# A change to a kernel

A Trainium2 kernel in raw Bass. Each change is traced through the code before it is run; then its result is given, and at the end why.

## The inputs

From the reference program:

~~~python
kernel_name = 'mk_adaln_d1_jaxref_r8_27b5dc'
~~~

The reference program's inputs, by name, type and shape:

~~~text
L0_attn_x: float32 [2, 2048, 256]
L0_attn_Wq: float32 [256, 256]
L0_attn_bq: float32 [256]
L0_attn_Wk: float32 [256, 256]
L0_attn_bk: float32 [256]
L0_attn_Wv: float32 [256, 256]
L0_attn_bv: float32 [256]
L0_attn_Wg: float32 [256, 256]
L0_attn_bg: float32 [256]
L0_attn_Wo: float32 [256, 256]
L0_attn_bo: float32 [256]
L0_ffn_W_up: float32 [1024, 256]
L0_ffn_W_gate: float32 [1024, 256]
L0_ffn_W_down: float32 [256, 1024]
L0_c: float32 [2, 256]
L0_wmod: float32 [256, 1536]
~~~

## The kernel

This version passes the check below. Parts that the changes do not touch are left out, as marked.

~~~python
import numpy as np
import concourse.bass as bass
from concourse import mybir
from contextlib import ExitStack
F32 = mybir.dt.float32
F16 = mybir.dt.float16
ALU = mybir.AluOpType
ACT = mybir.ActivationFunctionType
P = 128
B, T, D = 2, 2048, 256
H = 16
DK = D // H
CS = 64
E = 1024
DC = D // P
EC = E // P
TILES = 2
GT = TILES * P
CH = GT // CS
GROUPS = B * T // GT
FIRST = 5
ABS_CUTS = 2
WARM_UP = 12
PAIRS = EC // 2
HH = P // DK
VW = P + HH
LN_EPS = 1e-5
Q_EPS = 1e-8
DEN_EPS = 1e-6
S_N = 2.0 ** 5
S_W = 2.0 ** 10
S_O = 2.0 ** 4
S_H = 2.0 ** -7
S_QKVG = S_N * S_W
S_Y = S_O * S_W
# ... lines 36 to 50 left out
def block_kernel(nc, x, w_attn, w_out, b_attn, b_out, w_up, w_gate, w_down, c_t, w_mod,
                 rope_t, mask_t, ident_t, batch_t, out):
    ctx = ExitStack()
    with ctx:
        def sb(name, shape, dt=F32):
            return ctx.enter_context(nc.sbuf_tensor(name, shape, dt))
        def sem(name):
            return ctx.enter_context(nc.semaphore(name))
# ... lines 59 to 65 left out
        wa32 = sb("wa32", [P, DC, 4 * D])
        wo32 = sb("wo32", [P, DC, D])
        wf32 = sb("wf32", [P, 3, DC * E])
# ... lines 69 to 74 left out
        ca_scale = sb("ca_scale", [P, DC, B])
        cb_scale = sb("cb_scale", [P, DC, B])
        sb_shift = sb("sb_shift", [P, DC, B])
        gates = sb("gates", [B, 2 * D])
# ... lines 79 to 82 left out
        wa_hi = sb("wa_hi", [P, B, DC, 4 * D], F16)
# ... lines 84 to 92 left out
        thr = sb("thr", [P, 2, 3])
# ... lines 94 to 136 left out
        below = [hid_hi[:, 1].rearrange("p e t -> p (e t)"), hid_lo[:, 1].rearrange("p e t -> p (e t)")]
        abs_junk = hid[:, 0:2].rearrange("p a b c -> p (a b c)")
        bank = [ctx.enter_context(nc.psum_tensor(f"bank{i}", [P, 512], F32)) for i in range(8)]
# ... lines 140 to 166 left out
        abs_made, abs_added, scale_sum, scale_made, thr_made = [
            sem(n) for n in ("abs_made", "abs_added", "scale_sum", "scale_made", "thr_made")]
        below_made, ternary_made, gb_made = sem("below_made"), sem("ternary_made"), sem("gb_made")
# ... lines 170 to 193 left out
        out_v = out.rearrange("b (g s p) d -> b g p s d", s=TILES, p=P)
        def need(eng, semaphore, value):
            if not isinstance(value, int) or value > 0:
                eng.wait_ge(semaphore, value)
        def on(i, g):
            return not isinstance(i, int) or 0 <= g < GROUPS
        def upto(i, g):
            return 2 * i + g + 1 if not isinstance(i, int) else max(0, min(g + 1, GROUPS))
        def steps(eng, step):
            for t in range(-1, FIRST):
                step(0, t)
            with eng.Fori(0, (GROUPS - 1 - FIRST) // 2) as i:
                step(i, FIRST)
                step(i, FIRST + 1)
            for t in range(GROUPS - 1, GROUPS + 3):
                step(0, t)
        @block.sync
        def _(sp):
            def load_x(i, g):
                need(sp, ln_done[0], TILES * upto(i, g - 2))
                sp.dma_start(x_in[:, g % 2], x_v[g % 2, i + g // 2]).then_inc(x_loaded[g % 2], 16)
            def load_rope(i, g):
                need(sp, rope_multiplied, TILES * upto(i, g - 2))
                sp.dma_start(rope[:, g % 2], rope_t[i + g // 2].rearrange("p (s c) -> p s c", s=TILES))\
                  .then_inc(rope_loaded[g % 2], 16)
# ... lines 219 to 222 left out
            sp.dma_start(ident[:], ident_t).then_inc(s_ident, 16)
            sp.dma_start(wa32[:], w_attn.rearrange("(c p) n -> p c n", p=P)).then_inc(s_wa, 16)
            sp.dma_start(ba[:], b_attn).then_inc(s_ba, 16)
            load_rope(0, 0)
# ... lines 227 to 231 left out
            sp.dma_start(bo_rows[:], b_out.broadcast_to([P, D])).then_inc(s_wo, 16)
            sp.dma_start(wf32[:, 0].rearrange("p (c e) -> p c e", c=DC), w_up.rearrange("(c p) e -> p c e", p=P)).then_inc(s_wf[0], 16)
            sp.dma_start(wf32[:, 1].rearrange("p (c e) -> p c e", c=DC), w_gate.rearrange("(c p) e -> p c e", p=P)).then_inc(s_wf[1], 16)
            sp.dma_start(wf32[:, 2].rearrange("p (e d) -> p e d", e=EC), w_down.rearrange("(e p) d -> p e d", p=P)).then_inc(s_wf[2], 16)
            def step(i, k):
                if on(i, k + 1) and k >= 1:
                    load_x(i, k + 1)
                if on(i, k + 1) and k >= 0:
                    load_rope(i, k + 1)
                if on(i, k):
                    need(sp, x1_made, upto(i, k - 2))
                    sp.dma_start(x_res[:, k % 2], x_v[k % 2, i + k // 2]).then_inc(xr_loaded[k % 2], 16)
                if on(i, k - 3):
                    d = k - 3
                    sp.wait_ge(out_made, upto(i, d))
                    sp.dma_start(out_v[d % 2, i + d // 2], out_sb[:, d % 2]).then_inc(stored[d % 2], 16)
            steps(sp, step)
            for p in range(2):
                sp.wait_ge(stored[p], 16 * (GROUPS // 2))
        @block.gpsimd
        def _(pool):
            nc.gpsimd.memset(ones[:], 1.0).then_inc(const_made, 1)
            nc.gpsimd.memset(mean_mat[:], 1.0 / (D * E)).then_inc(const_made, 1)
            nc.gpsimd.memset(minus_half[:], -0.5).then_inc(const_made, 1)
            nc.gpsimd.memset(pick_a[:], 0.0).then_inc(picks_zeroed, 1)
            nc.gpsimd.memset(pick_o[:], 0.0).then_inc(picks_zeroed, 1)
            nc.gpsimd.memset(state[:, :, CH - 1], 0.0).then_inc(const_made, 1)
            nc.gpsimd.memset(v_ext[:, :, :, :, P:VW], 1.0).then_inc(const_made, 1)
            pool.wait_ge(picks_zeroed, 2)
            pool.wait_ge(const_made, 5)
            n = 0
            for b in range(B):
                for pick, value, rows in ((pick_a, S_N, (32 * b, 64 + 32 * b)), (pick_o, 2 * S_O, (64 * b, 64 * b + 32))):
                    for row in rows:
                        need(pool, picks_made, n)
                        nc.gpsimd.memset(pick[row:row + 1, b, :], value).then_inc(picks_made, 1)
                        n += 1
            pool.wait_ge(picks_made, n)
            def inverse_std(i, g, which):
                pool.wait_ge(ln_var[which], upto(i, g))
                nc.gpsimd.tensor_tensor(rstd[:, which], var_s[:, which], minus_half[:], ALU.pow)\
                  .then_inc(ln_rstd[which], 1)
            def less(m):
                pool.wait_ge(thr_made, 4)
                need(pool, ternary_made, m - 1)
                nc.gpsimd.tensor_scalar(below[m % 2], wf32[:, m], thr[:, 1, m:m + 1], None, ALU.is_lt).then_inc(below_made, 1)
            def setup(place):
                if place == "output weights":
                    pool.wait_ge(s_wo, 32)
                    for b in range(B):
                        pool.wait_ge(ga_spread, b + 1)
                        nc.gpsimd.tensor_tensor(wo_scaled[b], wo32[:], ga_rows[:, b:b + 1].broadcast_to([P, DC, D]), ALU.mult)\
                          .then_inc(wo_scl, 1)
                if place == "output split":
                    for b in range(B):
                        pool.wait_ge(wo_hi_made, b + 1)
                        nc.gpsimd.tensor_tensor(wo_lo[:, b], wo_scaled[b], wo_hi[:, b], ALU.subtract).then_inc(wo_lo_made, 1)
            def step(i, k):
                nxt, pr, at, ff, dn = k + 1, k, k - 1, k - 2, k - 3
                def add_state(c):
                    pool.wait_ge(kv_masked, CH * (upto(i, at) - 1) + c + 1)
                    nc.gpsimd.tensor_tensor(state[:, at % 2, c], state[:, at % 2, CH - 1], kv_m[:, c], ALU.add)\
                      .then_inc(state_made, 1)
                def add_rope(s):
                    pool.wait_ge(rope_multiplied, TILES * (upto(i, pr) - 1) + s + 1)
                    nc.gpsimd.tensor_tensor(rot[:, s], rot[:, s], neg[:, s], ALU.add).then_inc(rope_added, 1)
                def split_hidden(f, p):
                    pool.wait_ge(hid_hi_made, PAIRS * (upto(i, f) - 1) + p + 1)
                    nc.gpsimd.tensor_tensor(hid_lo[:, f % 2, 2 * p:2 * p + 2], hid[:, p],
                                            hid_hi[:, f % 2, 2 * p:2 * p + 2], ALU.subtract).then_inc(hid_lo_made, 1)
                def divide(s):
                    pool.wait_ge(num_gated, TILES * (upto(i, at) - 1) + s + 1)
                    nc.gpsimd.tensor_tensor(o[:, s].rearrange("p (h e) -> p h e", h=H),
                                            gated[:, s].rearrange("p (h e) -> p h e", h=H),
                                            rden[:, s].unsqueeze(2).broadcast_to([P, H, DK]), ALU.mult)\
                      .then_inc(o_made, 1)
                if on(i, at):
                    add_state(0)
                if k == 1:
                    setup("output weights")
                if on(i, dn):
                    split_hidden(dn, PAIRS - 1)
                if k == 0:
                    inverse_std(i, nxt, 0)
                if on(i, pr):
                    add_rope(0)
                if on(i, at):
                    add_state(1)
                    add_state(2)
                    add_state(3)
                if on(i, pr):
                    add_rope(1)
                if k == 1:
                    setup("output split")
                    less(0)
                    less(1)
                if k == 2:
                    less(2)
                if on(i, nxt) and k != 0:
                    inverse_std(i, nxt, 0)
                if on(i, dn):
                    pool.wait_ge(y2_gated, upto(i, dn))
                    need(pool, stored[dn % 2], 16 * (i + dn // 2))
                    nc.gpsimd.tensor_tensor(out_sb[:, dn % 2], y2g[:], x1[:, dn % 2], ALU.add).then_inc(out_made, 1)
                if on(i, at):
                    divide(0)
                    divide(1)
                if on(i, ff):
                    split_hidden(ff, 0)
                    split_hidden(ff, 1)
                    split_hidden(ff, 2)
                if on(i, at):
                    inverse_std(i, at, 1)
            steps(pool, step)
        @block.scalar
        def _(act):
            act.wait_ge(s_c, 16)
            nc.scalar.activation(c_th[:], c_sb[:], ACT.Tanh, scale=0.5).then_inc(c_tanh, 1)
            def sum_abs(m):
                act.wait_ge(s_wf[m], 16)
                width = DC * E // ABS_CUTS
                for q in range(ABS_CUTS):
                    need(act, abs_made, ABS_CUTS * m + q)
                    nc.scalar.activation(abs_junk[:, 0:width], wf32[:, m, width * q:width * (q + 1)], ACT.Abs,
                                         accum_out=abs_sums[:, m, q:q + 1]).then_inc(abs_made, 1)
            def setup(place):
                if place == "norm turned":
                    act.wait_ge(ca_made, 1)
                    act.wait_ge(s_wa, 16)
                    for c in range(DC):
                        nc.scalar.activation(wa_hi[:, 0, c], wa32[:, c], ACT.Copy, scale=ca_scale[:, c, 0:1])\
                          .then_inc(wa_hi_made, 1)
                    for half in range(2):
                        act.wait_ge(bias_sum, half + 1)
                        nc.scalar.activation(bias_a[:, 512 * half:512 * (half + 1)], bank[half][:], ACT.Copy, scale=S_W)\
                          .then_inc(bias_hi, 1)
                    for c in range(DC):
                        nc.scalar.activation(wa_hi[:, 1, c], wa32[:, c], ACT.Copy, scale=ca_scale[:, c, 1:2])\
                          .then_inc(wa_hi_made, 1)
                if place == "first exp":
                    sum_abs(0)
                if place == "sums":
                    sum_abs(1)
                    sum_abs(2)
                if place == "output weights":
                    for b in range(B):
                        act.wait_ge(gates_spread, b + 1)
                        nc.scalar.activation(ga_rows[:, b], ps_gates[b][:, 0:D], ACT.Copy, scale=0.25 * S_W).then_inc(ga_spread, 1)
                if place == "output split":
                    for b in range(B):
                        act.wait_ge(wo_scl, b + 1)
                        nc.scalar.activation(wo_hi[:, b], wo_scaled[b], ACT.Copy).then_inc(wo_hi_made, 1)
                    act.wait_ge(bo_scl, 2)
                    nc.scalar.activation(bias_o[:], bo_scaled[:], ACT.Copy).then_inc(bo_hi_made, 1)
                if place == "down gates":
                    act.wait_ge(thr_made, 5)
                    for b in range(B):
                        nc.scalar.activation(gb_scaled[:, b], ps_gates[b][:, D:2 * D], ACT.Copy, scale=prod3[:, 1:2]).then_inc(gb_made, 1)
            def step(i, k):
                nxt, pr, at, ff, dn = k + 1, k, k - 1, k - 2, k - 3
                def keys_exp(s):
                    act.wait_ge(neg_made, TILES * (upto(i, pr) - 1) + s + 1)
                    nc.scalar.activation(neg[:, s], neg[:, s], ACT.Exp).then_inc(exp_made, 1)
                def values_and_gate(s):
                    n = TILES * (upto(i, pr) - 1) + s + 1
                    act.wait_ge(vg_projected, n)
                    nc.scalar.activation(v_ext[:, pr % 2, s, :, 0:P],
                                         ps_vg[:, 0:D].rearrange("p (h v) -> p h v", h=2), ACT.Copy,
                                         scale=S_O / S_QKVG).then_inc(v_copied, 1)
                    nc.scalar.activation(gate_t[:, pr % 2, s], ps_vg[:, D:2 * D], ACT.Tanh,
                                         scale=0.5 / S_QKVG).then_inc(gate_made, 1)
                def tanh_up(p):
                    n = PAIRS * (upto(i, ff) - 1) + p + 1
                    act.wait_ge(up_made, n)
                    need(act, hid_lo_made, n - PAIRS)
                    nc.scalar.activation(hid[:, p], ps_up[p % 2], ACT.Tanh, scale=tanh_scale[:, 0:1])\
                      .then_inc(tanh_made, 1)
                def hidden_high(f, p):
                    act.wait_ge(hid_made, PAIRS * (upto(i, f) - 1) + p + 1)
                    nc.scalar.activation(hid_hi[:, f % 2, 2 * p:2 * p + 2], hid[:, p], ACT.Copy)\
                      .then_inc(hid_hi_made, 1)
                if on(i, at):
                    act.wait_ge(q_turned, upto(i, at))
                    nc.scalar.activation(q_t[:], ps_tr, ACT.Copy).then_inc(q_copied, 1)
                if on(i, dn):
                    hidden_high(dn, PAIRS - 1)
                if k == 1:
                    setup("output weights")
                if on(i, pr):
                    keys_exp(0)
                    if k < 3:
                        values_and_gate(0)
                if k == 0:
                    setup("first exp")
                if k == 1:
                    setup("down gates")
                if on(i, ff):
                    act.wait_ge(n2_turned, upto(i, ff))
                    for c in range(DC):
                        nc.scalar.activation(h2[:, c], ps_tr[:, c], ACT.Identity,
                                             scale=cb_scale[:, c, ff % 2:ff % 2 + 1],
                                             bias=sb_shift[:, c, ff % 2:ff % 2 + 1]).then_inc(h2_made, 1)
                    act.wait_ge(h2_made, DC * upto(i, ff))
                    nc.scalar.activation(h2_hi[:], h2[:], ACT.Copy).then_inc(h2_hi_made, 1)
                if on(i, pr):
                    keys_exp(1)
                if on(i, ff):
                    tanh_up(0)
# ... lines 440 to 444 left out
                if k == 1:
                    setup("output split")
                if on(i, ff):
                    hidden_high(ff, 0)
                    tanh_up(1)
                if on(i, at):
                    act.wait_ge(o_turned, upto(i, at))
                    nc.scalar.activation(o_hi[:], ps_tr, ACT.Copy).then_inc(o_hi_made, 1)
                if on(i, ff):
                    hidden_high(ff, 1)
                if on(i, pr) and k >= 3:
                    values_and_gate(1)
                if on(i, ff):
                    tanh_up(2)
                    hidden_high(ff, 2)
                if on(i, nxt):
                    act.wait_ge(n1_turned, upto(i, nxt))
                    nc.scalar.activation(n1_hi[:], ps_tr, ACT.Copy).then_inc(n1_hi_made, 1)
                if k == -1:
                    setup("norm turned")
                if k == 0:
                    setup("sums")
                if on(i, ff):
                    tanh_up(3)
            steps(act, step)
        @block.vector
        def _(dve):
            dve.wait_ge(c_tanh, 1)
            nc.vector.scalar_tensor_tensor(silu_c[:], c_th[:], 1.0, c_sb[:], ALU.add, ALU.mult).then_inc(silu_made, 1)
            def weights_low(b, c):
                dve.wait_ge(wa_hi_made, DC * b + c + 1)
                nc.vector.scalar_tensor_tensor(wa_lo[:, b, c], wa32[:, c], ca_scale[:, c, b:b + 1], wa_hi[:, b, c],
                                               ALU.mult, ALU.subtract).then_inc(wa_lo_made, 1)
            def ternary(m):
                dve.wait_ge(below_made, m + 1)
                nc.vector.scalar_tensor_tensor(w3[:, m], wf32[:, m], thr[:, 0, m:m + 1], below[m % 2],
                                               ALU.is_gt, ALU.subtract).then_inc(ternary_made, 1)
            def setup(place):
                if place == "normalised":
                    dve.wait_ge(mod_cols, 1)
                    nc.vector.tensor_scalar(shift[:, :, :, 0:2], ps_mod[:, :, :, 0:2], 0.5, None, ALU.mult).then_inc(shift_made, 1)
                    dve.wait_ge(shift_made, 1)
                    nc.vector.tensor_scalar(ca_scale[:], shift[:, :, :, 1], 1.0, S_W, ALU.add, ALU.mult).then_inc(ca_made, 1)
                    for b in range(B):
                        nc.vector.tensor_copy(sa_rows[:, :, :, b], shift[:, :, b, 0:1].unsqueeze(3)
                                              .broadcast_to([P, DC, 2, 32])).then_inc(sa_made, 1)
                if place == "norm split":
                    dve.wait_ge(ca_made, 1)
                    dve.wait_ge(s_wa, 16)
                    for c in range(DC):
                        weights_low(0, c)
                if place == "bias":
                    for half in range(2):
                        cols = slice(512 * half, 512 * (half + 1))
                        dve.wait_ge(bias_hi, half + 1)
                        nc.vector.scalar_tensor_tensor(bias_a[64:P, cols], bank[half][64:P, :], S_W, bias_a[64:P, cols],
                                                       ALU.mult, ALU.subtract).then_inc(bias_lo, 1)
                if place == "first rotated":
                    dve.wait_ge(gate_rows, 1)
                    nc.vector.tensor_scalar(gate_sign[:], bank[3][0:B, :], 0.0, 2.0, ALU.is_ge, ALU.mult).then_inc(gates_part, 1)
                    dve.wait_ge(gates_part, 1)
                    nc.vector.scalar_tensor_tensor(gate_abs[:], gate_sign[:], 1.0, bank[3][0:B, :], ALU.subtract, ALU.mult)\
                      .then_inc(gates_part, 1)
                    dve.wait_ge(gates_part, 2)
                    nc.vector.tensor_scalar(gate_sign[:], gate_sign[:], 1.0, None, ALU.subtract).then_inc(gates_part, 1)
                    dve.wait_ge(gates_part, 3)
                    nc.vector.scalar_tensor_tensor(gates[:], gate_abs[:], 0.5, gate_sign[:], ALU.max, ALU.mult).then_inc(gates_made, 1)
                if place == "second columns":
                    dve.wait_ge(mod_cols, 2)
                    nc.vector.tensor_scalar(cb_scale[:], ps_mod[:, :, :, 3], 0.5, 1.0, ALU.mult, ALU.add).then_inc(second_made, 1)
                    nc.vector.tensor_scalar(sb_shift[:], ps_mod[:, :, :, 2], 0.5 * S_N, None, ALU.mult).then_inc(second_made, 1)
                if place == "output bias":
                    dve.wait_ge(ga_spread, B)
                    dve.wait_ge(s_wo, 32)
                    for b in range(B):
                        r = slice(64 * b, 64 * b + 64)
                        nc.vector.tensor_tensor(bo_scaled[r], bo_rows[r], ga_rows[r, b], ALU.mult).then_inc(bo_scl, 1)
                if place == "output bias low":
                    dve.wait_ge(bo_hi_made, 1)
                    for b in range(B):
                        r = slice(64 * b + 32, 64 * b + 64)
                        nc.vector.tensor_tensor(bias_o[r], bo_scaled[r], bias_o[r], ALU.subtract).then_inc(bo_lo_made, 1)
                if place == "sums":
                    dve.wait_ge(abs_made, 3 * ABS_CUTS)
                    nc.vector.tensor_reduce(scale3[:], abs_sums[:], axis=mybir.AxisListType.X, op=ALU.add).then_inc(abs_added, 1)
                    dve.wait_ge(s_mask, 16)
                if place == "scales":
                    dve.wait_ge(scale_sum, 1)
                    nc.vector.tensor_scalar(scale3[:], bank[0][:, 0:3], Q_EPS, None, ALU.add).then_inc(scale_made, 1)
                    dve.wait_ge(scale_made, 1)
                    nc.vector.tensor_scalar(thr[:, 0], scale3[:], 0.5, None, ALU.mult).then_inc(thr_made, 1)
                    nc.vector.tensor_scalar(thr[:, 1], scale3[:], -0.5, None, ALU.mult).then_inc(thr_made, 1)
                    nc.vector.tensor_scalar(tanh_scale[:], scale3[:, 0:1], 0.5 / S_N, None, ALU.mult).then_inc(thr_made, 1)
                    nc.vector.tensor_tensor(prod3[:, 0:1], scale3[:, 0:1], scale3[:, 1:2], ALU.mult).then_inc(thr_made, 1)
                    dve.wait_ge(thr_made, 4)
                    nc.vector.scalar_tensor_tensor(prod3[:, 1:2], prod3[:, 0:1], 0.25 / S_H, scale3[:, 2:3],
                                                   ALU.mult, ALU.mult).then_inc(thr_made, 1)
            def tile_stats(i, g, which, src):
                for s in range(TILES):
                    nc.vector.bn_stats(stats[:, which, s], src[:, s]).then_inc(ln_stats[which], 1)
            def mean_var(i, g, which):
                for s in range(TILES):
                    nc.vector.bn_aggr(mv[:, which, s], stats[:, which, s]).then_inc(ln_mv[which], 1)
                dve.wait_ge(ln_mv[which], TILES * upto(i, g))
                nc.vector.tensor_scalar(var_s[:, which], mv[:, which, :, 1], LN_EPS, S_N ** -2, ALU.add, ALU.mult)\
                  .then_inc(ln_var[which], 1)
            def normalise(i, g, which, src, dst):
                dve.wait_ge(ln_rstd[which], upto(i, g))
                for s in range(TILES):
                    nc.vector.tensor_scalar(dst[:, s], src[:, s], mv[:, which, s, 0:1], rstd[:, which, s:s + 1],
                                            ALU.subtract, ALU.mult).then_inc(ln_done[which], 1)
            def step(i, k):
                nxt, pr, at, ff, dn = k + 1, k, k - 1, k - 2, k - 3
                def mask_state(c):
                    dve.wait_ge(kv_summed, CH * (upto(i, at) - 1) + c + 1)
                    nc.vector.tensor_tensor(kv_m[:, c], ps_kv, mask[:], ALU.mult).then_inc(kv_masked, 1)
                def rotate(s):
                    dve.wait_ge(qk_projected, TILES * (upto(i, pr) - 1) + s + 1)
                    if s == 0:
                        dve.wait_ge(rope_loaded[pr % 2], 16 * (i + pr // 2 + 1))
                    heads = ps_qk[:, :].rearrange("p (h f) -> p h f", f=DK)
                    pairs = ps_qk[:, :].rearrange("p (h f u) -> p h f u", f=DK // 2, u=2)
                    nc.vector.tensor_tensor(rot[:, s].rearrange("p (h f) -> p h f", f=DK), heads,
                                            rope[:, pr % 2, s, 0:DK].unsqueeze(1).broadcast_to([P, 2 * H, DK]), ALU.mult)
                    nc.vector.tensor_tensor(neg[:, s].rearrange("p (h f u) -> p h f u", f=DK // 2, u=2), pairs[:, :, :, ::-1],
                                            rope[:, pr % 2, s, DK:2 * DK].rearrange("p (f u) -> p f u", u=2).unsqueeze(1)
                                            .broadcast_to([P, 2 * H, DK // 2, 2]), ALU.mult).then_inc(rope_multiplied, 1)
                def negative(s):
                    n = TILES * (upto(i, pr) - 1) + s + 1
                    dve.wait_ge(rope_added, n)
                    nc.vector.tensor_scalar(neg[:, s], rot[:, s], 0.0, None, ALU.min).then_inc(neg_made, 1)
                def elu_one(s):
                    n = TILES * (upto(i, pr) - 1) + s + 1
                    dve.wait_ge(exp_made, n)
                    nc.vector.scalar_tensor_tensor(qk[:, pr % 2, s], rot[:, s], 0.0, neg[:, s], ALU.max, ALU.add)\
                      .then_inc(qk_made, 1)
                def silu_gate(f, p):
                    n = PAIRS * (upto(i, f) - 1) + p + 1
                    dve.wait_ge(gate_up_made, n)
                    dve.wait_ge(tanh_made, n)
                    nc.vector.scalar_tensor_tensor(hid[:, p], hid[:, p], 1.0, ps_gate[p % 2], ALU.add, ALU.mult)\
                      .then_inc(hid_part, 1)
                    dve.wait_ge(hid_part, n)
                    nc.vector.scalar_tensor_tensor(hid[:, p], hid[:, p], S_H / S_N ** 2, ps_up[p % 2], ALU.mult, ALU.mult)\
                      .then_inc(hid_made, 1)
                def gate_num(s):
                    n = TILES * (upto(i, at) - 1) + s + 1
                    dve.wait_ge(num_made, n)
                    nc.vector.tensor_scalar(den[:, s].rearrange("p (h e) -> p h e", h=2), ps_num[s][:, :, P:VW],
                                            DEN_EPS, None, ALU.add).then_inc(den_made, 1)
                    nc.vector.scalar_tensor_tensor(gated[:, s].rearrange("p (h e) -> p h e", h=2),
                                                   gate_t[:, at % 2, s].rearrange("p (h e) -> p h e", h=2), 1.0,
                                                   ps_num[s][:, :, 0:P], ALU.add, ALU.mult)
                    dve.wait_ge(den_made, n)
                    nc.vector.reciprocal(rden[:, s], den[:, s]).then_inc(num_gated, 1)
                if on(i, dn):
                    silu_gate(dn, PAIRS - 1)
                if on(i, at):
                    mask_state(0)
                if k == 1:
                    setup("sums")
                if on(i, ff):
                    normalise(i, ff, 1, x1[:, ff % 2], n2)
                if on(i, pr):
                    rotate(0)
                if k == 0:
                    weights_low(1, 0)
                if on(i, at):
                    mask_state(1)
                if on(i, pr):
                    negative(0)
                if on(i, at):
                    mask_state(2)
                if on(i, pr):
                    elu_one(0)
                if on(i, nxt) and k != 0:
                    dve.wait_ge(x_loaded[nxt % 2], 16 * (i + nxt // 2 + 1))
                    tile_stats(i, nxt, 0, x_in[:, nxt % 2])
                    dve.wait_ge(ln_stats[0], TILES * upto(i, nxt))
                if on(i, at):
                    mask_state(3)
                if on(i, pr):
                    rotate(1)
                if k == 0:
                    weights_low(1, 1)
                if k == 1:
                    setup("scales")
                    setup("output bias")
                if on(i, nxt) and k != 0:
                    mean_var(i, nxt, 0)
                if on(i, ff):
                    dve.wait_ge(h2_hi_made, upto(i, ff))
                    nc.vector.tensor_tensor(h2_lo[:], h2[:], h2_hi[:], ALU.subtract).then_inc(h2_lo_made, 1)
                if on(i, dn):
                    dve.wait_ge(y2_made, upto(i, dn))
                    need(dve, out_made, upto(i, dn) - 1)
                    nc.vector.tensor_tensor(y2g[:], ps_y2, gb_scaled[:, dn % 2:dn % 2 + 1].broadcast_to([P, TILES, D]),
                                            ALU.mult).then_inc(y2_gated, 1)
                if on(i, at):
# ... lines 644 to 646 left out
                if k == 0:
                    setup("second columns")
                if on(i, at):
                    gate_num(1)
                if k == -1:
                    setup("normalised")
                if on(i, nxt) and k != 0:
                    normalise(i, nxt, 0, x_in[:, nxt % 2], n1)
                if on(i, ff):
                    silu_gate(ff, 0)
                if on(i, pr):
                    elu_one(1)
                if k == 1:
                    setup("output bias low")
                    ternary(0)
                if on(i, ff):
                    silu_gate(ff, 1)
                if on(i, at):
                    dve.wait_ge(o_hi_made, upto(i, at))
                    nc.vector.tensor_tensor(o_lo[:], ps_tr, o_hi[:], ALU.subtract).then_inc(o_lo_made, 1)
                if on(i, ff):
                    silu_gate(ff, 2)
                if on(i, at):
                    dve.wait_ge(y_made, upto(i, at))
                    dve.wait_ge(xr_loaded[at % 2], 16 * (i + at // 2 + 1))
                    need(dve, out_made, upto(i, at) - 2)
                    nc.vector.scalar_tensor_tensor(x1[:, at % 2], ps_y, 1.0 / S_Y, x_res[:, at % 2], ALU.mult, ALU.add)\
                      .then_inc(x1_made, 1)
                    dve.wait_ge(x1_made, upto(i, at))
                    tile_stats(i, at, 1, x1[:, at % 2])
                    dve.wait_ge(ln_stats[1], TILES * upto(i, at))
                if on(i, nxt):
                    dve.wait_ge(n1_hi_made, upto(i, nxt))
                    nc.vector.tensor_tensor(n1_lo[:], ps_tr, n1_hi[:], ALU.subtract).then_inc(n1_lo_made, 1)
                if k == -1:
                    setup("norm split")
                    dve.wait_ge(x_loaded[1], 16)
                    tile_stats(i, 1, 0, x_in[:, 1])
                    dve.wait_ge(ln_stats[0], 2 * TILES)
                    mean_var(i, 1, 0)
                    setup("bias")
                    normalise(i, 1, 0, x_in[:, 1], n1)
                if k == 0:
                    setup("first rotated")
                if k == 1:
                    ternary(1)
                if k == 2:
                    ternary(2)
                if on(i, at):
                    mean_var(i, at, 1)
            steps(dve, step)
        @block.tensor
        def _(pe):
            def mod_columns(kinds):
                for c in range(DC):
                    for n, which in kinds:
                        for kk in range(DC):
                            col = which * D + c * P
                            last = nc.tensor.matmul(ps_mod[:, c, :, n], wmod[:, kk, col:col + P], silu_c[:, kk],
                                                    start=kk == 0, stop=kk == DC - 1)
                last.then_inc(mod_cols, 1)
            def setup(place):
                if place == "norm made":
                    pe.wait_ge(s_wmod_a, 16)
                    pe.wait_ge(silu_made, 1)
                    mod_columns(((0, 0), (1, 1)))
                if place == "norm turned":
                    pe.wait_ge(sa_made, B)
                    pe.wait_ge(s_wa, 16)
                    pe.wait_ge(s_ba, 16)
                    pe.wait_ge(const_made, 5)
                    for half in range(2):
                        cols = slice(512 * half, 512 * (half + 1))
                        for c in range(DC):
                            nc.tensor.matmul(bank[half][:], sa_rows[:, c].rearrange("p a b n -> p (a b n)"),
                                             wa32[:, c, cols], start=c == 0, stop=False)
                        nc.tensor.matmul(bank[half][:], ones[:], ba[:, cols], start=False, stop=True).then_inc(bias_sum, 1)
                    pe.wait_ge(picks_made, 4 * B)
                if place == "first projected":
                    pe.wait_ge(s_wmod_b, 16)
                    for kk in range(DC):
                        rhs = wmod[:, kk].rearrange("p (n d) -> p n d", n=6)[:, 2::3, :]
                        last = nc.tensor.matmul(bank[3][0:B, :].rearrange("p (n d) -> p n d", n=2), silu_c[:, kk], rhs,
                                                start=kk == 0, stop=kk == DC - 1)
                    last.then_inc(gate_rows, 1)
                if place == "first values":
                    pe.wait_ge(shift_made, 1)
                    mod_columns(((2, 3), (3, 4)))
                if place == "gates":
                    pe.wait_ge(gates_made, 1)
                    pe.wait_ge(s_batch, 16)
                    for b in range(B):
                        nc.tensor.matmul(ps_gates[b][:], batch_rows[:, b], gates[:], start=True, stop=True).then_inc(gates_spread, 1)
                if place == "mean":
                    pe.wait_ge(abs_added, 1)
                    nc.tensor.matmul(bank[0][:, 0:3], mean_mat[:], scale3[:], start=True, stop=True).then_inc(scale_sum, 1)
                if place == "before output":
                    pe.wait_ge(wo_lo_made, B)
                    pe.wait_ge(bo_lo_made, 2)
                if place == "before up":
                    pe.wait_ge(ternary_made, 2)
                    pe.wait_ge(gb_made, B)
                if place == "before down":
                    pe.wait_ge(ternary_made, 3)
            pe.wait_ge(const_made, 2)
            for _ in range(WARM_UP):
                nc.tensor.matmul(bank[6][:, 0:P], mean_mat[:], mean_mat[:], start=True, stop=True)
            def turn(src):
                for s in range(TILES):
                    for c in range(DC):
                        last = nc.tensor.transpose(ps_tr[:, c, s * P:(s + 1) * P], src[:, s, c * P:(c + 1) * P], ident[:])
                return last
            def step(i, k):
                nxt, pr, at, ff, dn = k + 1, k, k - 1, k - 2, k - 3
                def project(s, cols, dst, b, sig, first):
                    toks = slice(s * P, (s + 1) * P)
                    if first:
                        pe.wait_ge(wa_lo_made, DC * (b + 1))
                    for c in range(DC):
                        nc.tensor.matmul(dst[:], n1_hi[:, c, toks], wa_hi[:, b, c, cols], start=c == 0, stop=False)
                        nc.tensor.matmul(dst[:], n1_hi[:, c, toks], wa_lo[:, b, c, cols], start=False, stop=False)
                        nc.tensor.matmul(dst[:], n1_lo[:, c, toks], wa_hi[:, b, c, cols], start=False, stop=False)
                    if first:
                        pe.wait_ge(bias_lo, 2)
                    nc.tensor.matmul(dst[:], pick_a[:, b], bias_a[:, cols], start=False, stop=True).then_inc(sig, 1)
                def project_qk(s):
                    if s == 0:
                        need(pe, x1_made, upto(i, pr - 2))
                        pe.wait_ge(n1_lo_made, upto(i, pr))
                    else:
                        pe.wait_ge(rope_multiplied, TILES * (upto(i, pr) - 1) + 1)
                    project(s, slice(0, 2 * D), ps_qk, pr % 2, qk_projected, s == 0 and k in (0, 1))
                def project_vg(s):
                    if s == 0:
                        if k < 3:
                            need(pe, gate_made, TILES * upto(i, pr - 1))
                        else:
                            need(pe, y2_gated, upto(i, dn))
                    else:
                        pe.wait_ge(gate_made, TILES * (upto(i, pr) - 1) + 1)
                    project(s, slice(2 * D, 4 * D), ps_vg, pr % 2, vg_projected, False)
                def sum_kv(c):
                    s, r = c // 2, slice(CS * (c % 2), CS * (c % 2 + 1))
                    if c == 0:
                        need(pe, num_gated, TILES * (upto(i, at) - 1) - 1)
                        if k == 1:
                            pe.wait_ge(second_made, 2)
                        pe.wait_ge(v_copied, TILES * upto(i, at))
                    else:
                        pe.wait_ge(kv_masked, CH * (upto(i, at) - 1) + c)
                    for h in range(2):
                        last = nc.tensor.matmul(ps_kv[:, h], qk[r, at % 2, s, D + h * P:D + (h + 1) * P],
                                                v_ext[r, at % 2, s, h], start=c == 0 and h == 0, stop=c == CH - 1,
                                                skip_group_check=True)
                    last.then_inc(kv_summed, 1)
                def numerator(s):
# ... lines 803 to 805 left out
                    else:
                        need(pe, rope_multiplied, TILES * upto(i, pr))
                    pe.wait_ge(state_made, CH * (upto(i, at) - 1) + 2 * s + 2)
                    for c in (2 * s, 2 * s + 1):
# ... lines 810 to 814 left out
                def up_gate(p):
                    n = PAIRS * (upto(i, ff) - 1) + p + 1
                    if p == 0:
                        pe.wait_ge(h2_lo_made, upto(i, ff))
                    need(pe, hid_made, n - 2)
                    for dst, w, sig in ((ps_up[p % 2], w_up3, up_made), (ps_gate[p % 2], w_gate3, gate_up_made)):
                        for e in range(2):
                            ee = slice((2 * p + e) * P, (2 * p + e + 1) * P)
                            for c in range(DC):
                                nc.tensor.matmul(dst[:, e], w[:, c, ee], h2_hi[:, c], start=c == 0, stop=False)
                                last = nc.tensor.matmul(dst[:, e], w[:, c, ee], h2_lo[:, c], start=False, stop=c == DC - 1)
                        last.then_inc(sig, 1)
                def down(s):
                    if s == 0:
                        pe.wait_ge(hid_lo_made, PAIRS * upto(i, dn) - 1)
                        need(pe, gate_made, TILES * upto(i, pr - 1))
                    toks = slice(s * P, (s + 1) * P)
                    for e in range(EC):
                        if s == 0 and e == EC - 2:
                            pe.wait_ge(hid_lo_made, PAIRS * upto(i, dn))
                        nc.tensor.matmul(ps_y2[:, s], hid_hi[:, dn % 2, e, toks], w_down3[:, e], start=e == 0, stop=False)
                        last = nc.tensor.matmul(ps_y2[:, s], hid_lo[:, dn % 2, e, toks], w_down3[:, e],
                                                start=False, stop=e == EC - 1)
                    if s == TILES - 1:
                        last.then_inc(y2_made, 1)
                if on(i, at):
                    pe.wait_ge(qk_made, TILES * upto(i, at))
                    need(pe, n1_lo_made, upto(i, pr))
                    turn(qk[:, at % 2]).then_inc(q_turned, 1)
                    sum_kv(0)
                if k == 1:
                    setup("gates")
                if on(i, pr):
                    project_qk(0)
                if k == 0:
                    setup("first projected")
                if k == 3:
                    setup("before down")
                if on(i, at):
                    sum_kv(1)
                if on(i, dn):
                    down(0)
                elif k in (0, 1, 2):
                    project_vg(0)
                if k == 0:
                    setup("first values")
                if on(i, at):
                    sum_kv(2)
                if on(i, pr):
                    project_qk(1)
                if on(i, at):
                    sum_kv(3)
                if k == 1:
                    setup("mean")
                if on(i, ff):
                    pe.wait_ge(ln_done[1], TILES * upto(i, ff))
                    need(pe, q_copied, upto(i, at))
                    turn(n2).then_inc(n2_turned, 1)
                if on(i, dn):
                    down(1)
                elif k in (0, 1, 2):
                    project_vg(1)
                if on(i, at):
                    numerator(0)
                    numerator(1)
                if k == 2:
                    setup("before up")
                if on(i, ff):
                    up_gate(0)
# ... lines 884 to 887 left out
                if on(i, at):
                    pe.wait_ge(o_made, TILES * upto(i, at))
                    need(pe, h2_made, DC * upto(i, ff))
                    turn(o).then_inc(o_turned, 1)
                if on(i, pr) and k >= 3:
# ... lines 893 to 895 left out
                if k == 1:
                    setup("before output")
                if on(i, at):
                    pe.wait_ge(o_lo_made, upto(i, at))
# ... lines 900 to 905 left out
                            nc.tensor.matmul(ps_y[:, s], o_lo[:, c, toks], wo_hi[:, at % 2, c], start=False, stop=False)
                        last = nc.tensor.matmul(ps_y[:, s], pick_o[:, at % 2], bias_o[:], start=False, stop=True)
                    last.then_inc(y_made, 1)
                if k == -1:
                    setup("norm made")
                    pe.wait_ge(s_ident, 16)
                if on(i, nxt):
                    pe.wait_ge(ln_done[0], TILES * upto(i, nxt))
                    need(pe, o_lo_made, upto(i, at))
                    turn(n1).then_inc(n1_turned, 1)
                if k == -1:
                    setup("norm turned")
                if on(i, ff):
                    up_gate(3)
            steps(pe, step)
def kernel(**inputs):
    import concourse.bacc as bacc
    from concourse.bass_utils import run_bass_kernel_spmd
    a = {k.replace("L0_", ""): np.asarray(v) for k, v in inputs.items()}
    rope, mask, ident = constants()
    arrays = {
        "x": a["attn_x"],
        "w_attn": np.concatenate([a[f"attn_W{n}"].T for n in "qkvg"], 1),
        "w_out": a["attn_Wo"].T,
        "b_attn": np.concatenate([a[f"attn_b{n}"] for n in "qkvg"])[None],
        "b_out": a["attn_bo"][None],
        "w_up": a["ffn_W_up"].T,
        "w_gate": a["ffn_W_gate"].T,
# ... lines 934 to 938 left out
        "ident_t": ident,
        "batch_t": np.repeat(np.eye(B, dtype=np.float32)[:, :, None], P, 2),
    }
    arrays = {k: np.ascontiguousarray(v) for k, v in arrays.items()}
    nc = bacc.Bacc("TRN2", target_bir_lowering=False, num_devices=1)
    args = [nc.dram_tensor(f"in_{k}", v.shape, F32, kind="ExternalInput").ap() for k, v in arrays.items()]
    out = nc.dram_tensor("block_out", (B, T, D), F32, kind="ExternalOutput").ap()
# ... lines 946 to 949 left out
~~~

## The check

Each version is built for the chip and then run in the instruction-level simulator with its race detector on. The run must end, and the outputs must be finite and agree with the reference within bounds. A version can fail by a data race, a semaphore race, a deadlock, NaN or inf, wrong values, a read of memory that it has not written, or a refusal by the build. The simulator fills memory that was never written with NaN and refuses most reads of bytes that still belong to an earlier tile.

## Change 1, to the kernel above

~~~diff
--- before.py
+++ after.py
@@ -271,10 +271,6 @@
                 pool.wait_ge(ln_var[which], upto(i, g))
                 nc.gpsimd.tensor_tensor(rstd[:, which], var_s[:, which], minus_half[:], ALU.pow)\
                   .then_inc(ln_rstd[which], 1)
-            def less(m):
-                pool.wait_ge(thr_made, 4)
-                need(pool, ternary_made, m - 1)
-                nc.gpsimd.tensor_scalar(below[m % 2], wf32[:, m], thr[:, 1, m:m + 1], None, ALU.is_lt).then_inc(below_made, 1)
             def setup(place):
                 if place == "output weights":
                     pool.wait_ge(s_wo, 32)
@@ -307,14 +303,14 @@
                       .then_inc(o_made, 1)
                 if on(i, at):
                     add_state(0)
-                if k == 1:
-                    setup("output weights")
                 if on(i, dn):
                     split_hidden(dn, PAIRS - 1)
                 if k == 0:
                     inverse_std(i, nxt, 0)
                 if on(i, pr):
                     add_rope(0)
+                if k == 1:
+                    setup("output weights")
                 if on(i, at):
                     add_state(1)
                     add_state(2)
@@ -323,10 +319,6 @@
                     add_rope(1)
                 if k == 1:
                     setup("output split")
-                    less(0)
-                    less(1)
-                if k == 2:
-                    less(2)
                 if on(i, nxt) and k != 0:
                     inverse_std(i, nxt, 0)
                 if on(i, dn):
@@ -365,13 +357,12 @@
                         act.wait_ge(bias_sum, half + 1)
                         nc.scalar.activation(bias_a[:, 512 * half:512 * (half + 1)], bank[half][:], ACT.Copy, scale=S_W)\
                           .then_inc(bias_hi, 1)
-                    for c in range(DC):
-                        nc.scalar.activation(wa_hi[:, 1, c], wa32[:, c], ACT.Copy, scale=ca_scale[:, c, 1:2])\
+                        nc.scalar.activation(wa_hi[:, 1, half], wa32[:, half], ACT.Copy, scale=ca_scale[:, half, 1:2])\
                           .then_inc(wa_hi_made, 1)
                 if place == "first exp":
                     sum_abs(0)
+                    sum_abs(1)
                 if place == "sums":
-                    sum_abs(1)
                     sum_abs(2)
                 if place == "output weights":
                     for b in range(B):
@@ -415,10 +406,9 @@
                     nc.scalar.activation(q_t[:], ps_tr, ACT.Copy).then_inc(q_copied, 1)
                 if on(i, dn):
                     hidden_high(dn, PAIRS - 1)
-                if k == 1:
-                    setup("output weights")
                 if on(i, pr):
                     keys_exp(0)
+                if on(i, pr):
                     if k < 3:
                         values_and_gate(0)
                 if k == 0:
@@ -463,6 +453,7 @@
                 if k == -1:
                     setup("norm turned")
                 if k == 0:
+                    setup("output weights")
                     setup("sums")
                 if on(i, ff):
                     tanh_up(3)
@@ -475,6 +466,10 @@
                 dve.wait_ge(wa_hi_made, DC * b + c + 1)
                 nc.vector.scalar_tensor_tensor(wa_lo[:, b, c], wa32[:, c], ca_scale[:, c, b:b + 1], wa_hi[:, b, c],
                                                ALU.mult, ALU.subtract).then_inc(wa_lo_made, 1)
+            def less(m):
+                dve.wait_ge(thr_made, 4)
+                need(dve, ternary_made, m - 1)
+                nc.vector.tensor_scalar(below[m % 2], wf32[:, m], thr[:, 1, m:m + 1], None, ALU.is_lt).then_inc(below_made, 1)
             def ternary(m):
                 dve.wait_ge(below_made, m + 1)
                 nc.vector.scalar_tensor_tensor(w3[:, m], wf32[:, m], thr[:, 0, m:m + 1], below[m % 2],
@@ -499,12 +494,15 @@
                         dve.wait_ge(bias_hi, half + 1)
                         nc.vector.scalar_tensor_tensor(bias_a[64:P, cols], bank[half][64:P, :], S_W, bias_a[64:P, cols],
                                                        ALU.mult, ALU.subtract).then_inc(bias_lo, 1)
-                if place == "first rotated":
+                        if half == 0:
+                            weights_low(1, 0)
+                if place == "gate rows":
                     dve.wait_ge(gate_rows, 1)
                     nc.vector.tensor_scalar(gate_sign[:], bank[3][0:B, :], 0.0, 2.0, ALU.is_ge, ALU.mult).then_inc(gates_part, 1)
                     dve.wait_ge(gates_part, 1)
                     nc.vector.scalar_tensor_tensor(gate_abs[:], gate_sign[:], 1.0, bank[3][0:B, :], ALU.subtract, ALU.mult)\
                       .then_inc(gates_part, 1)
+                if place == "gate rows sign":
                     dve.wait_ge(gates_part, 2)
                     nc.vector.tensor_scalar(gate_sign[:], gate_sign[:], 1.0, None, ALU.subtract).then_inc(gates_part, 1)
                     dve.wait_ge(gates_part, 3)
@@ -608,15 +606,21 @@
                 if on(i, pr):
                     rotate(0)
                 if k == 0:
-                    weights_low(1, 0)
+                    weights_low(1, 1)
+                if k == 1:
+                    setup("scales")
                 if on(i, at):
                     mask_state(1)
                 if on(i, pr):
                     negative(0)
+                if k == 1:
+                    less(0)
                 if on(i, at):
                     mask_state(2)
                 if on(i, pr):
                     elu_one(0)
+                if k == 0:
+                    setup("gate rows")
                 if on(i, nxt) and k != 0:
                     dve.wait_ge(x_loaded[nxt % 2], 16 * (i + nxt // 2 + 1))
                     tile_stats(i, nxt, 0, x_in[:, nxt % 2])
@@ -626,9 +630,9 @@
                 if on(i, pr):
                     rotate(1)
                 if k == 0:
-                    weights_low(1, 1)
-                if k == 1:
-                    setup("scales")
+                    setup("gate rows sign")
+                if k == 1:
+                    ternary(0)
                     setup("output bias")
                 if on(i, nxt) and k != 0:
                     mean_var(i, nxt, 0)
@@ -658,12 +662,16 @@
                     elu_one(1)
                 if k == 1:
                     setup("output bias low")
-                    ternary(0)
+                    less(1)
+                if k == 2:
+                    less(2)
                 if on(i, ff):
                     silu_gate(ff, 1)
                 if on(i, at):
                     dve.wait_ge(o_hi_made, upto(i, at))
                     nc.vector.tensor_tensor(o_lo[:], ps_tr, o_hi[:], ALU.subtract).then_inc(o_lo_made, 1)
+                if k == 1:
+                    ternary(1)
                 if on(i, ff):
                     silu_gate(ff, 2)
                 if on(i, at):
@@ -686,10 +694,6 @@
                     mean_var(i, 1, 0)
                     setup("bias")
                     normalise(i, 1, 0, x_in[:, 1], n1)
-                if k == 0:
-                    setup("first rotated")
-                if k == 1:
-                    ternary(1)
                 if k == 2:
                     ternary(2)
                 if on(i, at):
@@ -842,12 +846,12 @@
                     need(pe, n1_lo_made, upto(i, pr))
                     turn(qk[:, at % 2]).then_inc(q_turned, 1)
                     sum_kv(0)
-                if k == 1:
-                    setup("gates")
                 if on(i, pr):
                     project_qk(0)
                 if k == 0:
                     setup("first projected")
+                if k == 1:
+                    setup("mean")
                 if k == 3:
                     setup("before down")
                 if on(i, at):
@@ -864,8 +868,6 @@
                     project_qk(1)
                 if on(i, at):
                     sum_kv(3)
-                if k == 1:
-                    setup("mean")
                 if on(i, ff):
                     pe.wait_ge(ln_done[1], TILES * upto(i, ff))
                     need(pe, q_copied, upto(i, at))
@@ -915,6 +917,8 @@
                     turn(n1).then_inc(n1_turned, 1)
                 if k == -1:
                     setup("norm turned")
+                if k == 0:
+                    setup("gates")
                 if on(i, ff):
                     up_gate(3)
             steps(pe, step)
~~~

### Trace

1. Hunks in order.
 - Pool loses `less`, which wrote `below` and incremented `below_made`.
 - Pool at k=1: "output weights" (`wo_scaled`, `wo_scl`) moves behind `add_rope(0)`; the `less` calls at k=1 and k=2 go.
 - Act "norm turned": `wa_hi[:, 1, half]` is interleaved with the two bias copies.
 - Act: `sum_abs(1)` moves to "first exp"; "output weights" (`ps_gates` to `ga_rows`) moves from k=1 to the end of k=0.
 - DVE gains `less`. "bias" gains `weights_low(1, 0)`; "first rotated" is split into "gate rows" and "gate rows sign".
 - DVE k=0, 1, 2: `weights_low(1, 1)`, "scales", `less`, `ternary` and the gate parts are re-placed.
 - PE: "gates" moves from k=1 to the end of k=0; "mean" (`bank[0]`) moves to just after `project_qk(0)` at k=1.

2. `wa_hi_made` counts. Act issues (0,0), (0,1) for 1, 2; bias half 0; (1,0) for 3; bias half 1; (1,1) for 4. `half` runs 0, 1 and DC = 256/128 = 2, so both chunks are covered. DVE `weights_low(1, 0)` waits for 2·1+0+1 = 3 and comes after `bias_hi` ≥ 1. Does that circle back? Act's (1,0) needs only `bias_sum` ≥ 1 and the earlier `ca_made` and `s_wa`; PE increments `bias_sum` without waiting for `bias_lo`. It is free. `weights_low(1, 1)` waits for 4. `wa_lo_made` still runs (0,0), (0,1), (1,0), (1,1), so `pe.wait_ge(wa_lo_made, DC * (b + 1))` at 2 and 4 means the same chunks.

3. Abs sums: `abs_made` is raised in the order m = 0, 1, 2, and `need(act, abs_made, ABS_CUTS * m + q)` gives 0..5. `abs_junk` is `hid[:, 0:2]`, 2·2·256 = 1024 elements, which is `width`. The other printed user, `tanh_up`, starts at ff = 0, so at k=2. `s_wf[1]` is an up-front DMA. Nothing closes a cycle.

4. Gate rows at k=0. DVE "gate rows" waits `gate_rows` 1, from PE after `project_qk(0)`. `gates_part` goes 1, 2, then the sign part waits for 2 and 3, and `gates` is written with `gates_made` 1. The split keeps every wait. `bank[3]` is now read earlier than before.

5. Does PE "gates" at the end of k=0 deadlock? It waits `gates_made`. DVE reaches it after `elu_one(0)` (Act `keys_exp(0)`) and `rotate(1)`, which waits `qk_projected` 2. PE's `project_qk(1)` is earlier in the same step and waits only `rope_multiplied` 1. PE `turn(n1)` needs `ln_done[0]` 4, finished in k=-1. Act reaches "output weights" after `n1_hi`, itself after `turn(n1)`, and waits `gates_spread` 1, 2. DVE's later `n1_hi_made` 2 comes before that Act wait. No cycle.

6. Which banks can `ps_gates` occupy, now that it is filled earlier? Lines 140 to 166 are left out. Printed waits constrain it: "down gates" reads it after `thr_made` 5, hence after "mean" wrote `bank[0]`, so it is not that bank in the passing code. `project_qk`, `project_vg` and `sum_kv` write between the old "gates" and that read, so it is not theirs. "before up" waits `gb_made`, which fits the up and gate banks.

7. A sharper question: "gates" used to follow "second columns" in DVE order, since `gates_made` came at the end of k=0; now `gates_made` precedes that read of `ps_mod`. Would PE overwrite `ps_mod`? `sum_kv(0)` at k=1 holds `pe.wait_ge(second_made, 2)` before its first write, which marks `ps_mod` as sharing the `ps_kv` bank. In the old order that wait stood before "gates" and would have been redundant for it, because `gates_made` already followed. A different bank from `ps_gates` is therefore the consistent reading, though the declaration is not printed.

8. Between filling and "down gates", PE now also runs `turn(qk)` and `sum_kv(0)`, which write `ps_tr` and `ps_kv`. `up_gate(0)` starts at k=2 behind `gb_made` 2. Act reads `ps_gates[0]` while PE may write `ps_gates[1]`; each is indexed `[b][:]` and receives the 512 fp32 columns of `gates`, a whole 2 KiB bank, so they are different banks. By the PSUM page of the Trainium skill, different banks do not collide.

9. `ga_rows` is written one step sooner. Printed readers, Pool "output weights" and DVE "output bias", both wait `ga_spread` to 2. Whether it lies over another buffer is in left-out lines; no printed name shows it.

10. "mean" at k=1. PE waits `abs_added`; DVE "sums" stands after `mask_state(0)` and before `rotate(0)`, needing `kv_summed` 1 from `sum_kv(0)`, which PE has issued. It also needs `abs_made` 6 from Act's end of k=0. DVE "scales" is after `rotate(0)`; PE gives `qk_projected`, then `scale_sum`. DVE `mask_state(1)` comes next and PE's `sum_kv(1)` follows "mean", waiting `kv_masked` 1, already made. Act `keys_exp(0)` waits behind "scales" without feeding it. Clear. `bank[0]`'s earlier bias readers: Act's is covered by DVE's `bias_hi` waits, DVE's by order before `abs_added`.

11. `less` and `ternary` on DVE. Sequence: `less(0)`, `ternary(0)`, `less(1)`, `ternary(1)`, then k=2 `less(2)`, `ternary(2)`. `thr_made` 4 is raised on the same queue earlier. `ternary(m)` waits `below_made` 1, 2, 3; `less(2)` needs `ternary_made` 1 before rewriting `below[0]`. Every same-engine read-after-write has its semaphore, as the VectorE page of the Trainium skill requires. `wf32` is covered through `abs_made` to `abs_added` to `scale_sum`. Operands are SBUF tensors and a [P,1] scalar, legal for VectorE.

12. Does `below` meet another user? It is slot 1 of `hid_hi` and `hid_lo`. Act writes slot 1 first for f = 1, at k=3, after `hid_made` 5, made by DVE after `ternary(2)`. Slot 0 is what k=2 uses. Pool's former order of `less` behind "output split" would matter only if `wo_scaled` shared fp16 `below`; `wo_scaled` takes fp32-scaled [P, DC, D] data and its definition is left out, so no printed overlap exists.

13. Pool at k=1: "output weights" waits `s_wo` 32 and `ga_spread` 2, both from before. `add_state(1)` then supplies `state_made` 2 for `numerator(0)`. Act "output split" waits `wo_scl` and `bo_scl` 2; DVE "output bias" stands behind `ternary(0)`, which needs only DVE's own `less(0)`. Pool "output split" then gets `wo_hi_made`, and `inverse_std` releases `normalise`. This chain has no back edge. DVE "output bias low" follows that and finds `bo_hi_made` coming from Act without a wait on later DVE work.

14. Weighing: the counts all match, and no cycle appears. The riskiest new access is PE's earlier write of `ps_gates` ahead of DVE's "second columns"; the `second_made` wait in `sum_kv` places `ps_mod` in another bank. The remaining doubt lies in unprinted aliases of `ga_rows` and `wo_scaled`. A pass is the forecast.

Verdict before the run: it passes the check (chance of passing: 80 in 100).

### Result

The version passed the check.

## Why change 1 passed

A near version deadlocked:

~~~text
DeadlockException: Deadlock detected!
simulate(): machine quiescent with 57 timeline(s) still parked — deadlock:
  core 0 I-1074: parked on SemWait { wait: SyncWait { sync_type: semaphore, id: 170, ant_name: Some("rope_added"), wait_mode: sem_ge_imm, wait_value: Some(3), wait_reg: None }, receive_overhead_ns: 7 }
  core 0 I-1973: parked on SemWait { wait: SyncWait { sync_type: semaphore, id: 179, ant_name: Some("kv_masked"), wait_mode: sem_ge_imm, wait_value: Some(3), wait_reg: None }, receive_overhead_ns: 29 }
[cut]
~~~

From that version to this one (the hunks that bear on the fault; 7 others are left out):

~~~diff
--- before.py
+++ after.py
@@ -304,6 +304,4 @@
                 if on(i, at):
                     add_state(0)
-                if k == 1:
-                    setup("output weights")
                 if on(i, dn):
                     split_hidden(dn, PAIRS - 1)
@@ -312,4 +310,6 @@
                 if on(i, pr):
                     add_rope(0)
+                if k == 1:
+                    setup("output weights")
                 if on(i, at):
                     add_state(1)
@@ -410,6 +409,4 @@
                 if on(i, pr):
                     keys_exp(0)
-                if k == 1:
-                    setup("output weights")
                 if on(i, pr):
                     if k < 3:
@@ -457,4 +454,5 @@
                     setup("norm turned")
                 if k == 0:
+                    setup("output weights")
                     setup("sums")
                 if on(i, ff):
@@ -852,5 +853,4 @@
                 if k == 1:
                     setup("mean")
-                    setup("gates")
                 if k == 3:
                     setup("before down")
@@ -918,4 +918,6 @@
                 if k == -1:
                     setup("norm turned")
+                if k == 0:
+                    setup("gates")
                 if on(i, ff):
                     up_gate(3)
~~~

The easiest place to break is the chain that carries the gate rows to Pool at k=1. In this version Act runs `setup("output weights")` at the end of k=0, before the k=1 `keys_exp(0)`, and Pool runs its own "output weights" after `add_rope(0)`. PE's "gates" also moves to the end of k=0, ahead of "mean", so the Act wait on `gates_spread` is fed before "sums".

The near version had Pool's "output weights" before `add_rope(0)` and Act's after `keys_exp(0)`. Pool waited for `ga_spread` from Act; Act sat in `keys_exp(0)` on `neg_made`; DVE's `negative(0)` waited for `rope_added` 2·(2-1)+0+1 = 3, matching I-1074; that increment is Pool's `add_rope(0)`, behind its own wait. The second entry, `kv_masked` 3, is likely PE's `sum_kv(3)` (4·0+3), starved because `mask_state(2)` stands after `negative(0)`. The engines of both entries are inferred from the values.

The original kernel put Act's "output weights" before `keys_exp(0)`, so its early Pool wait was met. The rule comes from the code: in-order queues and the waits printed on them.

On a chip. No chip run of this version is shown, and a pass in the simulator leaves that open.

The trace in hindsight. Step 13 decided it: `ga_spread` 2 is "both from before", so Pool does not block. It did not name the ring through `keys_exp(0)`, `negative(0)` and `add_rope(0)` that the near version shows; step 5 clears the PE and Act half.

Step 3 is false in "The other printed user, `tanh_up`": `silu_gate`, `hidden_high` and `split_hidden` also use `hid`; all first run at k=2 or later, so its conclusion stands.

Step 6's "so it is not that bank" does not follow: "mean" writes only `bank[0][:, 0:3]`, while "down gates" reads columns `D:2 * D`, so a read after that write would not by itself show another bank. Steps 6, 7, 9, 12 and 14 rest on left-out declarations. In step 7, `second_made` does not print the bank of `ps_mod`, so "places `ps_mod` in another bank" in step 14 is a guess. Step 13 also leans on the unprinted place of `negative(1)`. The pass settles these doubts for the simulator's run only.

To carry over. When setup work is moved on several in-order queues, check each moved wait against the per-step work behind it: here, whether Act's `ga_spread` increments depend on `add_rope(0)` that Pool issues after waiting for them.
